# A change to a kernel

A Trainium2 kernel in raw Bass. Each change is traced through the code before it is run; then its result is given, and at the end why.

## The inputs

From the reference program:

~~~python
kernel_name = 'mk_gnn_preln_d1_gnn_r8_00ccca'
_drawn_inputs = setup_inputs
def setup_inputs(seed: int=0):
    np.random.seed(seed)
    _w = jnp.asarray
    def _rec_inputs():
        import jax
        import jax.numpy as jnp
        _gk = jax.random.key(seed)
        x = -0.0003713 + 1 * jax.random.normal(jax.random.fold_in(_gk, 1), (6250, 256), jnp.float32)
        _s = jax.random.randint(jax.random.fold_in(_gk, 2), (50000,), 0, 6250, jnp.int32)
        _d = jax.random.randint(jax.random.fold_in(_gk, 3), (50000,), 0, 6250, jnp.int32)
        _loop = jnp.arange(6250, dtype=jnp.int32)
        src = jnp.concatenate([_s, _d, _loop])
        dst = jnp.concatenate([_d, _s, _loop])
        _o = jnp.argsort(dst, stable=True)
        src = src[_o]
        dst = dst[_o]
        edge_attr_64 = -9.77346e-05 + 0.999888 * jax.random.normal(jax.random.fold_in(_gk, 12), (106250, 64), jnp.float32)
        return (x, src, dst, edge_attr_64)
    x, src, dst, edge_attr_64 = _rec_inputs()
    def _L0_gnn_setup():
        import jax, jax.numpy as jnp
        import numpy as np
        ALPHA = 0.2
        key = jax.random.key(seed)
        ks = jax.random.split(key, 6)
        N, E, F_IN, F_OUT, E_DIM = (6250, 100000, 256, 256, 64)
        h = jax.random.normal(ks[0], (N, F_IN), dtype=jnp.float32)
        e_feat = jax.random.normal(ks[1], (E, E_DIM), dtype=jnp.float32)
        W = jax.random.normal(ks[2], (F_OUT, F_IN), dtype=jnp.float32) * (1.0 / np.sqrt(F_IN))
        A = jax.random.normal(ks[3], (1, 2 * F_OUT + E_DIM), dtype=jnp.float32) * 0.05
        src = jax.random.randint(ks[4], (E,), 0, N, dtype=jnp.int32)
        dst = jax.random.randint(ks[5], (E,), 0, N, dtype=jnp.int32)
        return {'h': h, 'e_feat': e_feat, 'W': W, 'A': A, 'src': src, 'dst': dst}
    _L0_gnn_all = _L0_gnn_setup()
    _L0_gnn_in = {k: v for k, v in _L0_gnn_all.items() if k in ('W', 'A')}
    del _L0_gnn_all
    return {'x': x, 'src': src, 'dst': dst, 'edge_attr_64': edge_attr_64, 'L0_gnn_W': _L0_gnn_in['W'], 'L0_gnn_A': _L0_gnn_in['A']}
def setup_inputs(seed=0):
    import zlib
    import numpy as np
    out = dict(_drawn_inputs(seed))
    spreads = {}
    factors = {}
    for name, (base, spread) in spreads.items():
        noise = np.random.default_rng([zlib.crc32(name.encode()), seed]).standard_normal(out[name].shape)
        drawn = base * np.exp(spread * noise) if base else spread * noise
        out[name] = jnp.asarray(drawn.astype(out[name].dtype))
    for name, factor in factors.items():
        out[name] = (out[name] * factor).astype(out[name].dtype)
    return out
~~~

## The kernel

This version passes the check below. Parts that the changes do not touch are left out, as marked.

~~~python
from contextlib import ExitStack
import concourse.bass as bass
from concourse import mybir
from concourse.alu_op_type import AluOpType as ALU
ACT = mybir.ActivationFunctionType
F32 = mybir.dt.float32
BF16 = mybir.dt.bfloat16
I32 = mybir.dt.int32
I16 = mybir.dt.int16
AX = mybir.AxisListType
SLOPE = 0.2
EPS = 1e-5
BIG = 2.0 ** 100
TINY = 1e-30
UNROLL = 4
HALO = 64
SHARED = 6
PAD_NODE = 10 ** 6
def on_row(table, index_column):
    return dict(in_=table, in_offset=bass.IndirectOffsetOnAxis(ap=index_column, axis=0), out_offset=None)
class Step:
    def __init__(self, c, i=None):
        self.c, self.i = c, i
    def times(self, m, add=0):
        rest = m * self.c + add
        if self.i is None:
            return rest
        assert rest >= 0, "a wait's value stays above zero"
        return UNROLL * m * self.i + rest
    def turns(self, n, d=0):
        rest = (self.c + d) // n
        return rest if self.i is None else UNROLL // n * self.i + rest
    def plus(self, d):
        return Step(self.c + d, self.i)
def wait(engine, semaphore, value):
    if not isinstance(value, int) or value > 0:
        engine.wait_ge(semaphore, value)
def gnn_kernel(nc, x, src, dst, edge_attr, W, A, out):
    N, F = x.shape
    E, FE = edge_attr.shape
    WN = CH = 125
    NW, NC = N // WN, E // CH
    assert N == NW * WN and E == NC * CH and F == 256
    KF = F // 128
    ONE, S, ROW = F, F + 1, F + 2
# ... lines 46 to 51 left out
    assert ON_PE == 2 * NP
    ST = F + 3
    G = NC // NW
    NB = NW + 1
    FRONT = 192
    PADDED = FRONT + CH * (NB * G - 2) + CH + HALO
    BACK = PADDED - FRONT - E
    BACK_ROWS = next(r for r in (16, 15, 14, 13, 12, 11, 10, 9, 8) if BACK % r == 0 and BACK // r + FRONT // 16 <= 256)
    EP = E // CH
    assert FRONT >= CH + HALO
    src_rows = src.rearrange("(b c p) -> c b p", b=10, p=CH)
    dst_rows = dst.rearrange("(b c p) -> c b p", b=10, p=CH)
    RB = NC // 10
# ... lines 65 to 71 stand in the diff
        def sb(name, shape, dt, where=top):
            return where.enter_context(nc.sbuf_tensor(name, shape, dt))
        def ps(name, shape, where=top):
            return where.enter_context(nc.psum_tensor(name, shape, F32))
        def sem(name, where=top):
            return where.enter_context(nc.semaphore(name))
# ... lines 78 to 83 left out
        rel_all = sb("rel_all", [CH, NB * G], F32)
        flag = sb("flag", [1, 1], I32)
        ae_bc = sb("ae_bc", [WN, FE], F32)
        WT = sb("WT", [128, KF, F], F32)
        ident = sb("ident", [128, 128], F32)
        with ExitStack() as ctx:
# ... lines 90 to 92 left out
            a_col = sb("a_col", [128, 2 * KF], F32, ctx)
            a_rep = sb("a_rep", [128, 2 * KF, WN], F32, ctx)
            ones = sb("ones", [128, WN], F32, ctx)
            uv_col = sb("uv_col", [128, KF, 2], F32, ctx)
# ... lines 97 to 104 left out
            rest = sb("rest", [WN, 2, NW], F32, ctx)
            rows = sb("rows", [RB, 2, 10, CH], I32, ctx)
            rows_f = sb("rows_f", [RB, 2, 10, CH], F32, ctx)
            first_node = sb("first_node", [CH, NB, G], I32, ctx)
# ... lines 109 to 115 stand in the diff
            line16 = sb("line16", [CH, EP], I16, ctx)
            rise = sb("rise", [CH, 2, EP], F32, ctx)
            low = sb("low", [CH, 6], F32, ctx)
            bad = sb("bad", [CH, 8], F32, ctx)
            bad_row = sb("bad_row", [1, 2], F32, ctx)
            turn_ps = ps("turn_ps", [128, NP + 1, 512], ctx)
            dots_ps = ps("dots_ps", [WN, ON_PE, 2], ctx)
            wt_ps = ps("wt_ps", [128, KF * F], ctx)
            uv_bc_ps = ps("uv_bc_ps", [WN, 2, F], ctx)
            small_ps = ps("small_ps", [128, 512], ctx)
            uv_ps = small_ps[:, 0:2 * KF]
# ... lines 127 to 161 left out
            pads_made = sem("pads_made", ctx)
            pads_out = sem("pads_out", ctx)
# ... lines 164 to 177 left out
            with nc.Block() as block:
                @block.sync
                def _(sp):
# ... lines 181 to 190 left out
                    for p, n in ((0, FRONT_P), (FRONT_P, CH - 1 - FRONT_P)):
                        sp.dma_start(line[p:p + n, :], bass.AP(tensor=dst.tensor, offset=dst.offset + EP * p,
                                                               ap=[[EP, n], [1, EP + HALO]])).then_inc(line_in, 16)
                    sp.dma_start(line[CH - 1:CH, 0:EP], dst[E - EP:E].rearrange("(p k) -> p k", p=1)).then_inc(line_in, 16)
                    line_of = lambda a: a.rearrange("(p k) -> p k", p=CH)
# ... lines 196 to 213 stand in the diff
                    for p, n in ((0, FRONT_P), (FRONT_P, WN - FRONT_P)):
                        sp.dma_start(table_tiles[p:p + n, NW - NT:NW - NT + ON_PE, :],
                                     hs[p:p + n, (NS - 1) % NH, 0:ON_PE, :]).then_inc(last_out, 16)
                    sp.wait_ge(line16_out, 16)
                    sp.wait_ge(last_out, 32)
                @block.gpsimd
                def _(pool):
                    nc.gpsimd.memset(ident[:], 0.0).then_inc(ident_made, 1)
                    pool.wait_ge(ident_made, 1)
# ... lines 223 to 229 stand in the diff
                    nc.gpsimd.iota(first_node[:], pattern=[[WN, NB], [0, G]], base=0,
                                   channel_multiplier=0).then_inc(iotas, 1)
                    nc.gpsimd.iota(node_i[:], pattern=[[WN, NW + 3]], base=-WN, channel_multiplier=1).then_inc(iotas, 1)
                    nc.gpsimd.iota(iota_i[:], pattern=[[1, 3 * WN]], base=-WN, channel_multiplier=0).then_inc(iotas, 1)
# ... lines 234 to 236 left out
                    for s in range(2):
                        pool.wait_ge(rows_in[s], 32)
                        nc.gpsimd.tensor_copy(rows_f[:, s], rows[:, s]).then_inc(rows_cast[s], 1)
                    def one(k):
                        h = k.c % NH
                        for j, (t0, t1, ready, value) in enumerate((
                                (0, ON_PE, s_kept, k.times(1, 1)),
                                (ON_PE, NT, dots_made, k.times(2 * ON_DVE, 2 * ON_DVE)))):
                            if k.c == NS - 1 and ready is s_kept:
# ... lines 246 to 264 left out
                def _(pe):
                    pe.wait_ge(ident_made, 2)
                    pe.wait_ge(weights_in, 48)
                    for f in range(KF):
                        for c in range(KF):
                            mm = nc.tensor.matmul(uv_ps[:, 2 * f:2 * f + 2], w_sb[:, c, 128 * f:128 * f + 128],
                                                  a_col[:, c::KF], start=(c == 0), stop=(c == KF - 1))
                    mm.then_inc(uv_summed, 1)
                    for s in range(2):
                        pe.wait_ge(a_rep_made, KF * (s + 1))
                        for c in range(KF):
                            mm = nc.tensor.matmul(uv_bc_ps[:, s, :], a_rep[:, KF * s + c, :], w_sb[:, c, :],
                                                  start=(c == 0), stop=(c == KF - 1))
                    mm.then_inc(uv_bc_summed, 1)
                    for a in range(KF):
                        for b in range(KF):
                            at = 128 * (KF * a + b)
                            mm = nc.tensor.transpose(wt_ps[:, at:at + 128], w_sb[:, b, 128 * a:128 * a + 128], ident[:])
                    mm.then_inc(wt_turned, 1)
                    def turn(k, q):
                        wait(pe, h_made, k.times(NT, 2 * q + 2))
                        for t in range(2):
                            for f in range(KF):
                                at = WN * (KF * t + f)
                                mm = nc.tensor.transpose(turn_ps[:, q, at:at + WN],
                                                         hs[:, k.c % NH, 2 * q + t, 128 * f:128 * f + 128],
                                                         ident[0:WN, 0:WN])
                        mm.then_inc(h_turned, 1)
                    def dots(k, q):
# ... lines 294 to 296 left out
                        for t in range(2):
                            for f in range(KF):
                                mm = nc.tensor.matmul(dots_ps[:, 2 * q + t, :], hT[:, q, t, f, :], uv_col[:, f, :],
                                                      start=(f == 0), stop=(f == KF - 1))
                        if q == NP - 1:
                            mm.then_inc(dots_done, 1)
                    pe.wait_ge(uv_kept, 1)
                    def turn_rows():
                        pe.wait_ge(wt_kept, 1)
                        pe.wait_ge(uv_bc_kept, 1)
                        for q in range(4):
                            pe.wait_ge(rows_cast[q // 2], 1)
                            for b in range(5):
                                mm = nc.tensor.transpose(turned_rows[q][0:CH, RB * b:RB * b + RB],
                                                         rows_f[:, q // 2, 5 * (q % 2) + b, :], ident[0:RB, 0:RB])
                            mm.then_inc(rows_turned, 1)
# ... lines 313 to 324 left out
                    nc.tensor.transpose(bad_ps, bad[:, 6:7], ident[0:CH, 0:CH]).then_inc(bad_turned, 1)
                @block.scalar
                def _(act):
                    act.dma_start(w_sb[:], W.rearrange("(c p) i -> p c i", p=128)).then_inc(weights_in, 16)
                    act.dma_start(a_col[:], A[0, 0:2 * F].rearrange("(c p) -> p c", p=128), allow_slow_non_contiguous=True).then_inc(weights_in, 16)
                    act.dma_start(ae_bc[:], A[0, 2 * F:2 * F + FE].partition_broadcast(WN)).then_inc(weights_in, 16)
                    for s, listed in ((0, src_rows), (1, dst_rows)):
                        for p, n in ((0, RB_P), (RB_P, RB - RB_P)):
                            act.dma_start(rows[p:p + n, s], listed[p:p + n]).then_inc(rows_in[s], 16)
# ... lines 334 to 336 left out
                    def relu(k, j):
                        h = k.c % 2
                        if j == 0:
                            wait(act, shift_made, k.times(1, 1))
                            for part in range(2):
                                wait(act, table_out[k.c % NH][part], 16 * (k.c // NH))
# ... lines 343 to 345 left out
                    def move(k, q):
                        wait(act, h_turned, k.times(NP, q + 1))
                        nc.scalar.copy(hT[:, q].rearrange("p t f n -> p (t f n)"),
                                       turn_ps[:, q, 0:2 * KF * WN]).then_inc(hT_kept, 1)
                    def one(k):
# ... lines 351 to 363 left out
                        nc.scalar.copy(hs[:, k.c % NH, 0:ON_PE, S], dots_ps[:, :, 0]).then_inc(s_kept, 1)
                        nc.scalar.copy(d_all[:, bass.ds(k.times(NT), ON_PE)], dots_ps[:, :, 1]).then_inc(dots_free, 1)
# ... lines 366 to 374 left out
                    nc.scalar.copy(WT[:].rearrange("p a f -> p (a f)"), wt_ps[:]).then_inc(wt_kept, 1)
# ... lines 376 to 382 left out
                def _(dve):
                    links = 9
                    def dot(k, j, s):
# ... lines 386 to 390 left out
                        nc.vector.tensor_tensor_reduce(junk[:, s, :], hs[:, k.c % NH, ON_PE + j, 0:F], uv_bc[:, s, :],
                                                       1.0, 0.0, ALU.mult, ALU.add, kept).then_inc(dots_made, 1)
                    def edges():
# ... lines 394 to 410 left out
                        for n, (m, a) in enumerate(((-1, -WN), (-1, 0), (1, 1 - WN), (1, 1 - 2 * WN), (-1, 0), (-1, 1))):
                            nc.vector.tensor_scalar(bad[:, n:n + 1], low[:, n:n + 1], float(m), float(a), ALU.mult,
                                                    ALU.add).then_inc(lows, 1)
                        dve.wait_ge(lows, 12)
                        nc.vector.tensor_reduce(bad[:, 6:7], bad[:, 0:6], AX.X, ALU.max).then_inc(bads, 3)
                    def normal(k, dots_of=None):
# ... lines 417 to 420 left out
                        for j in range(NT):
                            if j % GRP == 0:
                                wait(dve, x_in[h][j // GRP], 32 * k.turns(2, 2))
# ... lines 424 to 443 left out
                        nc.vector.tensor_scalar(nt["var"][:], nt["sq_all"][:], 1.0 / F, EPS, ALU.mult,
                                                ALU.add).then_inc(var_made, 1)
# ... lines 446 to 462 left out
                        nc.vector.scalar_tensor_tensor(out=shift[:, h], in0=nt["sum"][:], scalar=-0.5,
                                                       in1=rstd[:, h], op0=ALU.mult,
                                                       op1=ALU.mult).then_inc(shift_made, 1)
                        assert n[0] == links
                    nc.vector.memset(line[96:CH, EP:EP + HALO], PAD_NODE).then_inc(line_set, 1)
# ... lines 468 to 507 left out
        sorted_path(nc, shared)
        general_path(nc, shared)
def sorted_path(nc, g):
# ... lines 511 to 517 stand in the diff
        "WN", "CH", "NW", "NC", "NB", "G", "F", "FE", "KF", "ROW", "S", "FRONT"))
    GE = G * CH
    WIDE = CH + 2 * HALO
    LEFT, RIGHT = SHARED + 1, SHARED - 1
    chunk_list = ([(-1, G - RIGHT + b) for b in range(RIGHT)] + [(0, b) for b in range(G)]
                  + [(1, b) for b in range(LEFT)])
    PER_WINDOW = len(chunk_list)
    parts = [range(0, 6), range(6, 12), range(12, 17), range(17, 22), range(22, PER_WINDOW)]
    EARLY = 4
    assert RIGHT + G == 22
    def in_window(w, n):
        kb, b = chunk_list[n]
        if w.i is not None:
            return True
        return 0 <= G * (w.c + kb) - 1 + b < NC
    with ExitStack() as ctx:
        def sb(name, shape, dt):
            return ctx.enter_context(nc.sbuf_tensor(name, shape, dt))
        def ps(name, shape):
            return ctx.enter_context(nc.psum_tensor(name, shape, F32))
        def sem(name):
            return ctx.enter_context(nc.semaphore(name))
        FULL = 128
        rows = sb("gathered_rows", [FULL, UNROLL, G, ROW], F32)
        index = sb("index", [FULL, UNROLL, G], I32)
# ... lines 543 to 550 stand in the diff
        d_dst = sb("d_dst", [CH, G], F32)
# ... lines 552 to 558 stand in the diff
        both = sb("both", [CH, 2, G], F32)
        leaky = sb("leaky", [CH, 2, G], F32)
        below = sb("below", [CH, G], F32)
        ex = sb("ex", [CH, 2, G], F32)
# ... lines 563 to 565 left out
        agg = sb("agg", [WN, F], F32)
        aggT = sb("aggT", [128, KF, WN], F32)
        o = sb("o", [WN, 2, F], F32)
        acc = ps("acc", [WN, 2, 512])
# ... lines 570 to 577 stand in the diff
        index_cleared = sem("index_cleared")
        gathered = [sem(f"gathered{s}") for s in range(UNROLL)]
# ... lines 580 to 597 stand in the diff
        ex_made = sem("ex_made")
        rel_kept = sem("rel_kept")
        wts_made = sem("wts_made")
        wts_used = sem("wts_used")
        den_made = sem("den_made")
        agg_made = sem("agg_made")
        agg_turned = sem("agg_turned")
        aggT_kept = sem("aggT_kept")
        z_made = sem("z_made")
        o_made = sem("o_made")
# ... lines 608 to 610 left out
        def steps(engine, one):
            turns = (NW - 2) // UNROLL - 1
            for c in range(UNROLL):
# ... lines 614 to 619 left out
        def has(k, d, n):
            return k.i is not None or 0 <= k.c + d < n
# ... lines 622 to 627 left out
        with nc.Block() as block:
            @block.sync
            def _(sp):
                def load(k):
                    h = k.c % 2
                    edges = k.times(GE)
                    wait(sp, prepared, k.times(1, -1))
                    if has(k, 0, NW):
                        for p, n in ((0, FRONT_P), (FRONT_P, CH - FRONT_P)):
                            sp.dma_start(ef[p:p + n, h], edge_attr[bass.ds(edges, GE), :].rearrange(
                                "(g p) c -> p g c", p=CH)[p:p + n]).then_inc(loaded[h], 16)
                    sp.dma_start(dst_bc[:, h], dst16_pad[bass.ds(edges, GE)].partition_broadcast(128)
                                 ).then_inc(loaded[h], 16)
                    sp.dma_start(dst_wide[:, h], wide_rows(dst_pad, k)).then_inc(loaded[h], 16)
                def wide_rows(padded, k):
                    at = padded[bass.ds(k.times(GE, FRONT - CH - HALO), (G - 1) * CH + WIDE)]
                    return bass.AP(tensor=at.tensor, offset=at.offset, ap=[[CH, G], [1, WIDE]])
                def one(k):
# ... lines 646 to 657 stand in the diff
                        for p, n in ((0, FRONT_P), (FRONT_P, WN - FRONT_P)):
                            sp.dma_start(out[bass.ds(w.times(WN, p), n), :], o[p:p + n, h]).then_inc(stored[h], 16)
                def body():
                    load(Step(0))
                    load(Step(1))
# ... lines 663 to 667 left out
            def _(pool):
                def one(k):
                    s = k.c % UNROLL
                    if not has(k, 0, NW):
# ... lines 672 to 675 left out
                    for j in range(G):
                        pool.indirect_dma_start(out=rows[:, s, j, :],
                                                **on_row(table, index[:, s, j:j + 1])).then_inc(gathered[s], 16)
                def body():
                    nc.gpsimd.memset(index[:], 0).then_inc(index_cleared, 1)
                    pool.sem_inc(slot_free, UNROLL)
# ... lines 682 to 684 left out
            def _(pe):
                def targets(k):
                    h = k.c % 2
                    wait(pe, is_dst_made, k.times(1, 1))
                    wait(pe, d_kept, k.times(1, -1))
                    here = [b for b in range(G) if k.i is not None or k.c < 2 or G * k.c - 1 + b < NC]
                    for b in here:
                        hot = [(is_dst[:, CH * b:CH * b + CH], 1)]
# ... lines 693 to 697 left out
                        for n, (one_hot, w) in enumerate(hot):
                            mm = nc.tensor.matmul(d_ps[:, h, 3 * b:3 * b + 3], one_hot, d3_now[:, h, w, :],
                                                  start=(n == 0), stop=(n == len(hot) - 1))
                    mm.then_inc(d_summed, 1)
                def sums(w, part):
                    mine = [n for n in parts[part] if in_window(w, n)]
                    if mine:
                        wait(pe, wts_made, w.times(5, part))
                    first = next(n for n in range(PER_WINDOW) if in_window(w, n))
                    last = max(n for n in range(PER_WINDOW) if in_window(w, n))
                    for n in mine:
                        kb, b = chunk_list[n]
                        chunk = G * (w.c + kb) - 1 + b
                        mm = nc.tensor.matmul(acc[:, w.c % 2, 0:F + 1], wts[:, n, :],
                                              rows[0:CH, chunk // G % UNROLL, chunk % G, 0:F + 1],
                                              start=(n == first), stop=(n == last))
                    if mine:
                        mm.then_inc(wts_used, 1)
# ... lines 716 to 760 stand in the diff
                if_sorted(pe, body)
            @block.scalar
            def _(act):
                def indices(k):
                    nc.scalar.copy(index[0:CH, k.c % UNROLL, :], src_all[:, bass.ds(k.times(G), G)]).then_inc(index_made, 1)
                def one(k):
# ... lines 767 to 779 stand in the diff
                        nc.scalar.mul(agg[:], acc[:, h, 0:F], den[:, 1:2]).then_inc(agg_made, 1)
                        wait(act, agg_turned, k.times(1, -1))
                        wait(act, z_made, k.times(1, -2))
                        nc.scalar.copy(aggT[:].rearrange("p k n -> p (k n)"),
                                       aggT_ps[:].rearrange("p k n -> p (k n)")).then_inc(aggT_kept, 1)
                    if has(k, 0, NB):
                        wait(act, below_made, k.times(1, 1))
                        nc.scalar.activation(ex[:, h, :], below[:], ACT.Exp).then_inc(ex_made, 1)
                def body():
                    act.wait_ge(index_cleared, 1)
                    indices(Step(0))
                    indices(Step(1))
                    steps(act, one)
# ... lines 793 to 799 stand in the diff
                        dve.wait_ge(loaded[h], 16 * n_loads * k.turns(2, 2))
                    else:
                        dve.wait_ge(loaded[h], 16 * (n_loads * k.turns(2) + 2))
                    wait(dve, d_summed, k.times(1))
                    for to, of, w in ((slice(0, GE), slice(0, GE), 1),
                                      (slice(GE, GE + LEFT * CH), slice(0, LEFT * CH), 0),
                                      (slice(GE + LEFT * CH, None), slice(GE - RIGHT * CH, GE), 2)):
# ... lines 807 to 822 stand in the diff
                    dve.sem_inc(prepared, 1)
                def weights(w, part):
                    mine = [n for n in parts[part] if in_window(w, n)]
                    if not mine:
                        return
                    wait(dve, wts_used, w.times(5, part - 5) if w.i is not None or w.c else 0)
                    for n in mine:
                        kb, b = chunk_list[n]
                        h = (w.c + kb) % 2
                        at = WN * (1 - kb)
                        ins = nc.vector.tensor_scalar(wts[:, n, :], iota[:, at:at + WN], rel[:, h, b:b + 1],
                                                      ex[:, h, b:b + 1], ALU.is_equal, ALU.mult)
# ... lines 835 to 872 stand in the diff
                        dve.wait_ge(leaky_made, k.times(1, 1))
                        nc.vector.tensor_tensor(below[:], leaky[:, 0], leaky[:, 1], ALU.subtract).then_inc(below_made, 1)
                        dve.wait_ge(ex_made, k.times(1, 1))
# ... lines 876 to 893 stand in the diff
def general_path(nc, g):
    x_all, d_all, ae_bc, WT, ident, flag = (g[k] for k in ("x_all", "d_all", "ae_bc", "WT", "ident", "flag"))
    table, state, src, dst, edge_attr, out = (g[k] for k in ("table", "state", "src", "dst", "edge_attr", "out"))
    S, WN, CH, NW, NC, F, FE, KF, ROW, ST, N = (g[k] for k in ("S", "WN", "CH", "NW", "NC", "F", "FE", "KF", "ROW", "ST", "N"))
    DEN, MAX, DCOL = F, F + 1, F + 2
    with ExitStack() as ctx:
        def sb(name, shape, dt):
            return ctx.enter_context(nc.sbuf_tensor(name, shape, dt))
        def ps(name, shape):
            return ctx.enter_context(nc.psum_tensor(name, shape, F32))
        def sem(name):
            return ctx.enter_context(nc.semaphore(name))
# ... lines 906 to 910 left out
        ef = sb("g_ef", [CH, FE], F32)
# ... lines 912 to 919 left out
        row = sb("row", [CH, 2, CH], F32)
# ... lines 921 to 930 left out
        agg = sb("g_agg", [WN, F], F32)
        aggT = sb("g_aggT", [128, KF, WN], F32)
        ob = sb("g_ob", [WN, F], F32)
        aggT_ps = ps("g_aggT_ps", [128, KF, WN])
        z_ps = ps("g_z_ps", [WN, F])
# ... lines 936 to 938 left out
        gathered = sem("g_gathered")
# ... lines 940 to 950 left out
        agg_made = sem("g_agg_made")
        agg_turned = sem("g_agg_turned")
        aggT_kept = sem("g_aggT_kept")
        z_made = sem("g_z_made")
# ... lines 955 to 965 left out
        with nc.Block() as block:
            @block.sync
            def _(sp):
                def body():
# ... lines 970 to 975 left out
                    def load(c):
                        sp.dma_start(si[:], src[bass.ds(CH * c, CH)].rearrange("(p a) -> p a", a=1)).then_inc(loaded, 16)
                        sp.dma_start(di[:], dst[bass.ds(CH * c, CH)].rearrange("(p a) -> p a", a=1)).then_inc(loaded, 16)
                        sp.dma_start(ef[:], edge_attr[bass.ds(CH * c, CH), :]).then_inc(loaded, 16)
# ... lines 980 to 986 left out
                    with sp.Fori(0, NW) as w:
                        sp.wait_ge(ob_made, w + 1)
                        sp.dma_start(st[:], state[bass.ds(WN * w, WN), :]).then_inc(state_in, 16)
                        sp.wait_ge(ob_made, w + 2)
                        sp.dma_start(out[bass.ds(WN * w, WN), :], ob[:]).then_inc(stored, 16)
# ... lines 992 to 994 left out
            def _(pool):
                def body():
# ... lines 997 to 1001 left out
                    with pool.Fori(0, NC) as c:
                        pool.wait_ge(loaded, 48 * c + 48)
                        pool.sem_inc(pool_at, 1)
                        pool.indirect_dma_start(out=hg[:], **on_row(table, si[:])).then_inc(gathered, 16)
                        pool.indirect_dma_start(out=sg[:], **on_row(state, di[:])).then_inc(gathered, 16)
# ... lines 1007 to 1013 left out
            def _(pe):
                def body():
                    with pe.Fori(0, NC) as c:
                        pe.wait_ge(rep_made, 2 * c + 2)
                        for s in range(2):
                            mm = nc.tensor.transpose(row_ps[:, s, :], rep[:, s, :], ident[0:CH, 0:CH])
                        mm.then_inc(rows_turned, 1)
                        pe.wait_ge(wt_made, c + 1)
                        nc.tensor.matmul(sum_ps[:], wt[:], hg[:, 0:F + 1], start=True, stop=True).then_inc(summed, 1)
                    with pe.Fori(0, NW) as w:
                        pe.wait_ge(agg_made, w + 1)
                        for k in range(KF):
                            mm = nc.tensor.transpose(aggT_ps[:, k, :], agg[:, 128 * k:128 * k + 128], ident[0:WN, 0:WN])
                        mm.then_inc(agg_turned, 1)
                        pe.wait_ge(aggT_kept, w + 1)
                        for k in range(KF):
                            mm = nc.tensor.matmul(z_ps[:], aggT[:, k, :], WT[:, k, :], start=(k == 0), stop=(k == KF - 1))
                        mm.then_inc(z_made, 1)
                if_unsorted(pe, body)
            @block.scalar
            def _(act):
                def body():
# ... lines 1036 to 1038 left out
                    with act.Fori(0, NW) as w:
                        act.wait_ge(agg_turned, w + 1)
                        nc.scalar.copy(aggT[:].rearrange("p k n -> p (k n)"),
                                       aggT_ps[:].rearrange("p k n -> p (k n)")).then_inc(aggT_kept, 1)
                if_unsorted(act, body)
            @block.vector
            def _(dve):
                def body():
# ... lines 1047 to 1049 left out
                    nc.vector.memset(first[:, :, MAX], -BIG).then_inc(v, 1)
                    dve.wait_ge(v, 3)
                    dve.wait_ge(made, 2)
                    with dve.Fori(0, 5) as b:
                        dve.wait_ge(first_out, 16 * b + 16)
                        nc.vector.tensor_copy(first[:, :, DCOL], d_all[:, bass.ds(10 * b, 10)]).then_inc(first_ready, 1)
                    with dve.Fori(0, NC) as c:
# ... lines 1057 to 1061 left out
                        dstf, ee, r, lg, l, mx, m_new, twice = (col[:, i:i + 1] for i in range(8))
                        dve.wait_ge(loaded, 48 * c + 48)
                        dve.wait_ge(gathered, 32 * c + 32)
# ... lines 1065 to 1070 left out
                        nc.vector.tensor_scalar(rep[:, 0, :], ones[:], dstf, None, ALU.mult).then_inc(rep_made, 1)
# ... lines 1072 to 1121 left out
~~~

## The check

Each version is built for the chip and then run in the instruction-level simulator with its race detector on. The run must end, and the outputs must be finite and agree with the reference within bounds. A version can fail by a data race, a semaphore race, a deadlock, NaN or inf, wrong values, a read of memory that it has not written, or a refusal by the build. The simulator fills memory that was never written with NaN and refuses most reads of bytes that still belong to an earlier tile.

## Change 1, to the kernel above

~~~diff
--- before.py
+++ after.py
@@ -65,7 +65,6 @@
     RB_P = RB // 16 * 16
     dst_pad = nc.dram_tensor("dst_pad", (PADDED,), I32).ap()
     dst16_pad = nc.dram_tensor("dst16_pad", (NB * G * CH,), I16).ap()
-    r_pad = nc.dram_tensor("r_pad", (PADDED,), F32).ap()
     table = nc.dram_tensor("node_table", (N, ROW), F32).ap()
     state = nc.dram_tensor("node_state", (N, ST), F32).ap()
     with ExitStack() as top:
@@ -109,7 +108,6 @@
             node_i = sb("node_i", [WN, NW + 3], I32, ctx)
             iota_i = sb("iota_i", [CH, 3 * WN], I32, ctx)
             pad_i = sb("pad_i", [16, 256], I32, ctx)
-            pad_f = sb("pad_f", [16, 256], F32, ctx)
             pad_16 = sb("pad_16", [G, CH], I16, ctx)
             line = sb("line", [CH, EP + HALO], I32, ctx)
             line_f = sb("line_f", [CH, EP + HALO], F32, ctx)
@@ -196,18 +194,16 @@
                     back = lambda a: a[FRONT + E:PADDED].rearrange("(p k) -> p k", p=BACK_ROWS)
                     front = lambda a: a[0:FRONT].rearrange("(p k) -> p k", p=16)
                     sp.dma_start(line_of(dst_pad[FRONT:FRONT + E]), line_of(dst)).then_inc(pads_out, 16)
-                    sp.wait_ge(pads_made, 4)
+                    sp.wait_ge(pads_made, 3)
                     fc, bc = FRONT // 16, BACK // BACK_ROWS
                     sp.dma_start(front(dst_pad), pad_i[:, 0:fc]).then_inc(pads_out, 16)
                     sp.dma_start(back(dst_pad), pad_i[0:BACK_ROWS, fc:fc + bc]).then_inc(pads_out, 16)
-                    sp.dma_start(front(r_pad), pad_f[:, 0:fc]).then_inc(pads_out, 16)
-                    sp.dma_start(back(r_pad), pad_f[0:BACK_ROWS, 0:bc]).then_inc(pads_out, 16)
                     sp.dma_start(dst16_pad[0:CH].rearrange("(p k) -> p k", p=1), pad_16[0:1, :]).then_inc(pads_out, 16)
                     sp.dma_start(dst16_pad[CH + E:].rearrange("(p k) -> p k", k=CH), pad_16[1:G, :]).then_inc(pads_out, 16)
                     load(2)
                     for k in range(3, NS):
                         load(k)
-                    sp.wait_ge(pads_out, 16 * 7)
+                    sp.wait_ge(pads_out, 16 * 5)
                     sp.wait_ge(line16_made, 1)
                     sp.dma_start(line_of(dst16_pad[CH:CH + E]), line16[:]).then_inc(line16_out, 16)
                     sp.wait_ge(s_kept, NS)
@@ -223,7 +219,6 @@
                     nc.gpsimd.affine_select(out=ident[:], in_=ident[:], compare_op=ALU.not_equal, fill=1.0, base=0,
                                             pattern=[[-1, 128]], channel_multiplier=1).then_inc(ident_made, 1)
                     nc.gpsimd.memset(pad_i[:], PAD_NODE).then_inc(iotas, 1)
-                    nc.gpsimd.memset(pad_f[:], 0.0).then_inc(pads_made, 1)
                     nc.gpsimd.memset(pad_16[:], -1).then_inc(pads_made, 1)
                     pool.wait_ge(iotas, 1)
                     nc.gpsimd.memset(pad_i[:, 0:FRONT // 16], -PAD_NODE).then_inc(pads_made, 2)
@@ -511,7 +506,7 @@
     x_all, d3, node_id, iota, ae_bc, WT, ident = (g[k] for k in (
         "x_all", "d3", "node_id", "iota", "ae_bc", "WT", "ident"))
     src_all, rel_all, flag = (g[k] for k in ("src_all", "rel_all", "flag"))
-    table, dst_pad, dst16_pad, r_pad = (g[k] for k in ("table", "dst_pad", "dst16_pad", "r_pad"))
+    table, dst_pad, dst16_pad = (g[k] for k in ("table", "dst_pad", "dst16_pad"))
     FRONT_P = g["FRONT_P"]
     edge_attr, out = (g[k] for k in ("edge_attr", "out"))
     WN, CH, NW, NC, NB, G, F, FE, KF, ROW, S, FRONT = (g[k] for k in (
@@ -543,8 +538,7 @@
         ef = sb("ef", [CH, 2, G, FE], F32)
         ef_a = sb("ef_a", [CH, G, FE], F32)
         ee = sb("ee", [CH, 2, G], F32)
-        r = sb("r", [CH, 2, G], F32)
-        r_row = sb("r_row", [G, 2, CH], F32)
+        r = sb("r", [CH, 2, G + 2], F32)
         dst_bc = sb("dst_bc", [128, 2, GE], I16)
         is_dst = sb("is_dst", [WN, GE + (LEFT + RIGHT) * CH], BF16)
         d3_now = sb("d3_now", [WN, 2, 3, 3], BF16)
@@ -552,7 +546,6 @@
         dst_wide = sb("dst_wide", [G, 2, WIDE], I32)
         fall = sb("fall", [G, WIDE - 1], F32)
         cut = sb("cut", [G, 2, WIDE - 1], F32)
-        r_wide = sb("r_wide", [G, 2, WIDE], F32)
         fwd = sb("fwd", [G, WIDE], F32)
         bwd = sb("bwd", [G, WIDE], F32)
         top = sb("top", [G, CH], F32)
@@ -570,8 +563,11 @@
         z_ps = ps("z_ps", [WN, F])
         aggT_ps = ps("aggT_ps", [128, KF, WN])
         d_ps = ps("d_ps", [CH, 2, 512])
-        r_ps = ps("r_ps", [G, CH])
-        both_ps = ps("both_ps", [CH, 2, G])
+        turn_bank = ps("turn_bank", [CH, 512])
+        three_ps = turn_bank[0:G, 0:3 * CH]
+        wide_ps = three_ps[:, CH - HALO:2 * CH + HALO]
+        top_ps = turn_bank[:, 3 * CH:3 * CH + G]
+        ae_ps = ps("ae_ps", [CH, FE])
         loaded = [sem(f"loaded{h}") for h in range(2)]
         prepared = sem("prepared")
         index_made = sem("index_made")
@@ -580,18 +576,19 @@
         slot_free = sem("slot_free")
         ef_a_made = sem("ef_a_made")
         ee_made = sem("ee_made")
+        ae_kept = sem("ae_kept")
+        r_cleared = sem("r_cleared")
         r_made = sem("r_made")
-        r_turned = sem("r_turned")
-        r_row_made = sem("r_row_made")
-        r_out = [sem(f"r_out{h}") for h in range(2)]
-        r_wide_in = [sem(f"r_wide_in{h}") for h in range(2)]
+        r_passed = sem("r_passed")
+        wide_turned = sem("wide_turned")
         is_dst_made = sem("is_dst_made")
         d_summed = sem("d_summed")
         d_kept = sem("d_kept")
         fall_made = sem("fall_made")
         scanned = sem("scanned")
         top_made = sem("top_made")
-        both_turned = sem("both_turned")
+        top_turned = sem("top_turned")
+        near_made = sem("near_made")
         both_made = sem("both_made")
         leaky_made = sem("leaky_made")
         below_made = sem("below_made")
@@ -646,12 +643,6 @@
                     h = k.c % 2
                     if has(k, 2, NB):
                         load(k.plus(2))
-                    if has(k, 0, NB):
-                        wait(sp, both_turned, k.times(1, -1))
-                        wait(sp, r_out[h], 16 * k.turns(2, 2) if has(k, 0, NW) else 0)
-                        if not has(k, 0, NW):
-                            sp.wait_ge(r_out[1 - h], 16 * k.turns(2, 1))
-                        sp.dma_start(r_wide[:, h], wide_rows(r_pad, k)).then_inc(r_wide_in[h], 16)
                     if has(k, -2, NW):
                         w = k.plus(-2)
                         wait(sp, o_made, k.times(1, -1))
@@ -716,45 +707,54 @@
                     if part == 0 and mine:
                         pe.wait_ge(wts_used, w.times(5, 0))
                         pe.sem_inc(slot_free, 1)
+                def wide(k):
+                    h = k.c % 2
+                    if has(k, 0, NW):
+                        wait(pe, r_made, k.times(1, 1))
+                    wait(pe, r_passed, k.times(1))
+                    wait(pe, both_made, k.times(1))
+                    for n in range(3):
+                        mm = nc.tensor.transpose(three_ps[:, CH * n:CH * n + CH], r[:, h, n:n + G], ident[0:CH, 0:CH])
+                    mm.then_inc(wide_turned, 1)
+                def turn_agg(k):
+                    wait(pe, agg_made, k.times(1, 1))
+                    wait(pe, aggT_kept, k.times(1))
+                    for c in range(KF):
+                        mm = nc.tensor.transpose(aggT_ps[:, c, :], agg[:, 128 * c:128 * c + 128], ident[0:WN, 0:WN])
+                    mm.then_inc(agg_turned, 1)
+                def outer(k):
+                    wait(pe, aggT_kept, k.times(1, 1))
+                    wait(pe, o_made, k.times(1))
+                    for c in range(KF):
+                        mm = nc.tensor.matmul(z_ps[:], aggT[:, c, :], WT[:, c, :], start=(c == 0), stop=(c == KF - 1))
+                    mm.then_inc(z_made, 1)
                 def one(k):
                     w = k.plus(-1)
-                    if has(k, 0, NW):
-                        wait(pe, r_made, k.times(1, 1))
-                        wait(pe, r_row_made, k.times(1))
-                        nc.tensor.transpose(r_ps[:], r[:, k.c % 2, :], ident[0:CH, 0:CH]).then_inc(r_turned, 1)
+                    last = k.i is None and k.c == NB - 1
+                    if last:
+                        wide(k)
                     if has(k, -1, NW):
                         wait(pe, agg_made, k.times(1, -2))
                         sums(w, 0)
+                        sums(w, 1)
                     if has(k, -2, NW):
-                        wait(pe, agg_made, k.times(1, -1))
-                        wait(pe, aggT_kept, k.times(1, -2))
-                        for c in range(KF):
-                            mm = nc.tensor.transpose(aggT_ps[:, c, :], agg[:, 128 * c:128 * c + 128],
-                                                     ident[0:WN, 0:WN])
-                        mm.then_inc(agg_turned, 1)
+                        turn_agg(k.plus(-2))
                     if has(k, -1, NW):
-                        sums(w, 1)
+                        sums(w, 2)
+                    if has(k, -2, NW):
+                        outer(k.plus(-2))
+                    if has(k, 0, NB) and not last:
+                        wide(k)
+                    if has(k, -1, NW):
+                        sums(w, 3)
                     if has(k, 0, NB):
                         wait(pe, top_made, k.times(1, 1))
-                        wait(pe, both_made, k.times(1))
                         pe.sem_inc(pe_at, 1)
-                        nc.tensor.transpose(both_ps[:, 0, :], r_wide[:, k.c % 2, HALO:HALO + CH], ident[0:G, 0:G])
-                        nc.tensor.transpose(both_ps[:, 1, :], top[:], ident[0:G, 0:G]).then_inc(both_turned, 1)
-                    if has(k, -2, NW):
-                        wait(pe, aggT_kept, k.times(1, -1))
-                        wait(pe, o_made, k.times(1, -2))
-                        for c in range(KF):
-                            mm = nc.tensor.matmul(z_ps[:], aggT[:, c, :], WT[:, c, :], start=(c == 0),
-                                                  stop=(c == KF - 1))
-                        mm.then_inc(z_made, 1)
+                        nc.tensor.transpose(top_ps, top[:], ident[0:G, 0:G]).then_inc(top_turned, 1)
                     if has(k, 1, NB):
                         targets(k.plus(1))
-                    late = 2 if k.i is not None or k.c < NB - 2 else 3
-                    if has(k, -1, NW) and late == 3:
-                        sums(w, 2)
                     if has(k, -1, NW):
-                        for part in range(late, 5):
-                            sums(w, part)
+                        sums(w, 4)
                 def body():
                     targets(Step(0))
                     steps(pe, one)
@@ -767,13 +767,6 @@
                     h = k.c % 2
                     if has(k, 2, NW):
                         indices(k.plus(2))
-                    if has(k, 0, NW):
-                        wait(act, r_turned, k.times(1, 1))
-                        wait(act, r_out[h], 16 * k.turns(2))
-                        nc.scalar.copy(r_row[:, h, :], r_ps[:]).then_inc(r_row_made, 1)
-                        wait(act, r_row_made, k.times(1, 1))
-                        act.dma_start(r_pad[bass.ds(k.times(GE, FRONT), GE)].rearrange("(g p) -> g p", p=CH),
-                                      r_row[:, h, :]).then_inc(r_out[h], 16)
                     if has(k, -2, NW):
                         wait(act, den_made, k.times(2, -2))
                         wait(act, agg_turned, k.times(1, -2))
@@ -793,7 +786,7 @@
                 if_sorted(act, body)
             @block.vector
             def _(dve):
-                def prepare(k):
+                def hot(k):
                     h = k.c % 2
                     n_loads = 4
                     if has(k, 0, NW):
@@ -807,16 +800,17 @@
                         nc.vector.tensor_scalar(is_dst[:, to], dst_bc[0:WN, h, of],
                                                 node_id[:, bass.ds(k.times(1, w), 1)], None, ALU.is_equal)
                     nc.vector.tensor_copy(d3_now[:, h], d3[:, bass.ds(k.times(1), 3), :]).then_inc(is_dst_made, 1)
+                def edge_terms(k):
+                    h = k.c % 2
                     wait(dve, fall_made, k.times(2))
                     nc.vector.tensor_tensor(fall[:], dst_wide[:, h, 0:WIDE - 1], dst_wide[:, h, 1:WIDE],
                                             ALU.subtract).then_inc(fall_made, 1)
+                    if has(k, 0, NW):
+                        nc.vector.tensor_tensor(ef_a[:], ef[:, h], ae_ps[:].unsqueeze(1).broadcast_to([CH, G, FE]),
+                                                ALU.mult).then_inc(ef_a_made, 1)
                     dve.wait_ge(fall_made, k.times(2, 1))
                     nc.vector.tensor_scalar(cut[:, h, :], fall[:], BIG, None, ALU.mult).then_inc(fall_made, 1)
-                def edge_terms(k):
-                    h = k.c % 2
                     if has(k, 0, NW):
-                        nc.vector.tensor_tensor(ef_a[:], ef[:, h], ae_bc[:].unsqueeze(1).broadcast_to([CH, G, FE]),
-                                                ALU.mult).then_inc(ef_a_made, 1)
                         dve.wait_ge(ef_a_made, k.times(1, 1))
                         nc.vector.tensor_reduce(ee[:, h, :], ef_a[:], AX.X, ALU.add).then_inc(ee_made, 1)
                     dve.wait_ge(fall_made, k.times(2, 2))
@@ -835,38 +829,42 @@
                     ins.then_inc(wts_made, 1)
                 def one(k):
                     h = k.c % 2
-                    if has(k, 0, NW):
-                        s = k.c % UNROLL
-                        dve.wait_ge(gathered[s], 16 * G * k.turns(UNROLL, UNROLL))
-                        dve.wait_ge(ee_made, k.times(1, 1))
-                        nc.vector.tensor_tensor(r[:, h, :], rows[0:CH, s, :, S], ee[:, h, :], ALU.add).then_inc(r_made, 1)
                     if has(k, -2, NW):
                         dve.wait_ge(wts_used, k.times(5, -6))
                         nc.vector.tensor_scalar(den[:, 0:1], acc[:, h, F:F + 1], TINY, None, ALU.max).then_inc(den_made, 1)
                         dve.wait_ge(den_made, k.times(2, -3))
                         nc.vector.reciprocal(den[:, 1:2], den[:, 0:1]).then_inc(den_made, 1)
-                    if has(k, 1, NB):
-                        prepare(k.plus(1))
                     if has(k, 0, NB):
                         dve.wait_ge(d_summed, k.times(1, 1))
                         nc.vector.tensor_reduce(d_dst[:], d_ps[:, h, 0:3 * G].rearrange("p (g c) -> p g c", c=3), AX.X, ALU.add).then_inc(d_kept, 1)
                         wait(dve, wts_made, k.times(5, -2))
                         nc.vector.tensor_copy(rel[:, h, :], rel_all[:, bass.ds(k.times(G), G)]).then_inc(rel_kept, 1)
+                    if has(k, 1, NB):
+                        hot(k.plus(1))
+                    if has(k, 0, NW):
+                        s = k.c % UNROLL
+                        dve.wait_ge(gathered[s], 16 * G * k.turns(UNROLL, UNROLL))
+                        dve.wait_ge(ee_made, k.times(1, 1))
+                        nc.vector.tensor_tensor(r[:, h, 2:G + 2], rows[0:CH, s, :, S], ee[:, h, :],
+                                                ALU.add).then_inc(r_made, 1)
+                        dve.wait_ge(r_made, k.times(1, 1))
+                        nc.vector.tensor_copy(r[:, 1 - h, 0:2], r[:, h, G:G + 2]).then_inc(r_passed, 1)
                     if has(k, 0, NB):
-                        dve.wait_ge(r_wide_in[h], 16 * k.turns(2, 2))
-                        dve.wait_ge(fall_made, k.times(2, 2))
+                        wait(dve, r_passed, k.times(1))
+                        dve.wait_ge(d_kept, k.times(1, 1))
+                        nc.vector.tensor_tensor(both[:, 0, :], r[:, h, 1:G + 1], d_dst[:], ALU.add).then_inc(near_made, 1)
+                        dve.wait_ge(wide_turned, k.times(1, 1))
                         nc.vector.tensor_tensor_scan(fwd[:, 1:HALO + CH], cut[:, h, 0:HALO + CH - 1],
-                                                     r_wide[:, h, 1:HALO + CH], -BIG, ALU.add, ALU.max)
+                                                     wide_ps[:, 1:HALO + CH], -BIG, ALU.add, ALU.max)
                         nc.vector.tensor_tensor_scan(bwd[:, WIDE - 2:HALO - 1:-1], cut[:, h, WIDE - 2:HALO - 1:-1],
-                                                     r_wide[:, h, WIDE - 2:HALO - 1:-1], -BIG, ALU.add,
+                                                     wide_ps[:, WIDE - 2:HALO - 1:-1], -BIG, ALU.add,
                                                      ALU.max).then_inc(scanned, 1)
                         dve.wait_ge(scanned, k.times(1, 1))
                         nc.vector.tensor_tensor(top[:], fwd[:, HALO:HALO + CH], bwd[:, HALO:HALO + CH],
                                                 ALU.max).then_inc(top_made, 1)
-                        dve.wait_ge(both_turned, k.times(1, 1))
-                        dve.wait_ge(d_kept, k.times(1, 1))
-                        nc.vector.tensor_tensor(both[:], both_ps[:], d_dst[:].unsqueeze(1).broadcast_to([CH, 2, G]),
-                                                ALU.add).then_inc(both_made, 1)
+                        dve.wait_ge(top_turned, k.times(1, 1))
+                        nc.vector.tensor_tensor(both[:, 1, :], top_ps, d_dst[:], ALU.add).then_inc(both_made, 1)
+                        dve.wait_ge(near_made, k.times(1, 1))
                         dve.wait_ge(both_made, k.times(1, 1))
                         nc.vector.scalar_tensor_tensor(out=leaky[:], in0=both[:], scalar=SLOPE, in1=both[:],
                                                        op0=ALU.mult, op1=ALU.max).then_inc(leaky_made, 1)
@@ -876,18 +874,22 @@
                         dve.wait_ge(rel_kept, k.times(1, 1))
                     if has(k, -1, NW):
                         weights(k.plus(-1), EARLY)
+                    if has(k, 0, NW):
+                        for part in range(EARLY):
+                            weights(k, part)
                     if has(k, -2, NW):
                         dve.wait_ge(z_made, k.times(1, -1))
                         wait(dve, stored[h], 32 * k.turns(2, -2))
                         nc.vector.tensor_tensor(o[:, h, :], z_ps[:], x_all[:, bass.ds(k.times(1, -2), 1), :]
                                                 .rearrange("p a f -> p (a f)"), ALU.add).then_inc(o_made, 1)
-                    if has(k, 0, NW):
-                        for part in range(EARLY):
-                            weights(k, part)
                     if has(k, 1, NB):
                         edge_terms(k.plus(1))
                 def body():
-                    prepare(Step(0))
+                    nc.vector.tensor_copy(ae_ps[:], ae_bc[:]).then_inc(ae_kept, 1)
+                    nc.vector.memset(r[:], 0.0).then_inc(r_cleared, 1)
+                    dve.wait_ge(ae_kept, 1)
+                    dve.wait_ge(r_cleared, 1)
+                    hot(Step(0))
                     edge_terms(Step(0))
                     steps(dve, one)
                 if_sorted(dve, body)
~~~

### Trace

1. Hunks in order.
- `r_pad` (DRAM) and `pad_f` (SBUF) go. So do their two pad DMAs and one memset: `pads_made` 4→3, `pads_out` 7→5.
- The `sorted_path` unpack drops `r_pad`. `r` grows to `[CH, 2, G + 2]`; `r_row` and `r_wide` go.
- PSUM: `r_ps` and `both_ps` become `turn_bank` (views `three_ps`, `wide_ps`, `top_ps`) and `ae_ps`.
- Semaphores: `ae_kept`, `r_cleared`, `r_passed`, `wide_turned`, `top_turned`, `near_made` replace `r_turned`, `r_row_made`, `r_out`, `r_wide_in`, `both_turned`.
- SP loses the `r_wide` load. PE gets `wide`, `turn_agg`, `outer` and a new order. ACT loses the `r_row` block.
- DVE: `prepare` is split into `hot` and `edge_terms`. `one` is reordered, and `body` gains a copy and a memset.

2. Constants: NW=50, NC=850, G=17, NB=51, GE=2125, LEFT=7, RIGHT=5, WIDE=253, 29 chunks per window.
Pads: `pad_16` gives 1 and `pad_i` gives 2, so 3 matches. DMAs are dst, front, back and two of dst16, so 5 matches.
The dictionary `shared` is in left-out lines, so whether it names `r_pad` cannot be read.

3. PSUM space. acc takes 2 banks, z 1, aggT 1 and d 2, then `turn_bank` takes 2048 bytes (1) and `ae_ps` 256 bytes (1): eight. The old list had `r_ps` and `both_ps` in the last two places, also eight. SBUF shrinks by `r_row` and `r_wide` against two columns per half of `r`.

4. Does `wide_ps` hold the old values? Its columns run from 61 to 314, width 253 = WIDE.
`dst_wide` row g starts at edge GE*k−CH−HALO+CH*g, so its centre is chunk 17k−1+g.
Column c of `r[:, h]` is chunk 17k−2+c, because `r[:, h, 2:G + 2]` takes the chunks of step k and `r[:, 1 - h, 0:2], r[:, h, G:G + 2]` hands on the last two.
Transpose n puts chunk 17k−2+n+g at columns 125n: left, centre, right. `r[:, h, 1:G + 1]` is the centre, as `near` needs.

5. The ends. At k=0, columns 0 and 1 are zero from `nc.vector.memset(r[:], 0.0)`, replacing the zero front pad.
At k=50 there is no new r. h=0, columns 0:2 came from step 49, and columns 2: are stale from step 48.
Does stale data leak? Chunk 850 onward has dst PAD_NODE, so `fall` at the seam is about −994000 and `cut` about −1.3e36, finite in fp32; the maximum cannot cross. Rows g≥1 are pads that `in_window` rejects (849+b<850 only for b=0). Their `below` is at most 0, since top includes the centre itself, so exp stays finite.

6. Reads of `r` by PE. `wide(0)` waits `r_made` 1; that increment follows `dve.wait_ge(r_cleared, 1)`, so the memset is covered. `wide(k)` waits `r_passed` k, the handover from step k−1. For k=50 that is 50, and steps 0 to 49 give exactly 50.
Overwrites: step k writes columns 2: of half h, last read by `wide(k-2)`, and columns 0:2 of half 1−h, last read by `wide(k-1)`. DVE waited `wide_turned` k in step k−1, which covers both. `near` readers are covered by `near_made`.

7. Bank sharing in `turn_bank`. The PSUM page says a TensorE write and a VectorE read in one bank and quadrant collide even at disjoint columns.
The scans read `wide_ps`; PE next writes `top_ps` only after `top_made`, which follows `dve.wait_ge(scanned, ...)`. DVE reads `top_ps` with `.then_inc(both_made, 1)`, and the next `wide` has `wait(pe, both_made, k.times(1))`. The two sides alternate. A cleared written-bit does no harm, as that page says data stays, and no transpose here accumulates.

8. `ae_ps`: DVE alone writes it (fp32) and reads it, after `ae_kept`. The multiply takes one PSUM input beside `ef`. Each scan takes `cut` from SBUF and `wide_ps` from PSUM; `top_ps` meets SBUF `d_dst`. The limit of one PSUM tensor input holds. All start at partition 0.

9. Split of `prepare`. `edge_terms(k+1)` now reads `dst_wide` after `hot(k+1)`, which waited `loaded`. The removed `fall_made` wait before the scans is still met: `dve.wait_ge(fall_made, k.times(2, 2))` closes `edge_terms` before `prepared` rises. `ef` was consumed by `ef_a_made`, so SP's `load(k+2)`, waiting `prepared` k+1, cannot overtake its readers.
`fall` and `cut` reuse: `fall_made` 2k, and `scanned` from step k−2.

10. What did the removed ACT waits protect? `indices(k+2)` overwrites index slot (k+2)%4 without a wait; gather k−2 read it. The old `r_turned` wait implied that gather was over. Is there another? ACT's `one(k-1)` ends by waiting `below_made` k. DVE makes that after step k−1's wait on `gathered`, itself after step k−2's. For k=2, slot 0: `below_made` 2 covers gather 0. Ordered.

11. PE order at a middle step, k=10: sums(9,0), sums(9,1), turn_agg(8), sums(9,2), outer(8), wide(10), sums(9,3), top, targets(11), sums(9,4).
Window 0 part 0 is empty, so weights of window w part p bring `wts_made` to 5w+p, as PE waits. Parts 0 to 3 of window 9 came in DVE step 9.
turn_agg needs `agg_made` 9: ACT after `den_made` 18; DVE den waits `wts_used` 44 = 5·8+4, done in PE step 9. outer needs `aggT_kept` 9 and `o_made` 8, from step 9.
DVE then does d_dst, hot(11), r(10), near, and waits `wide_turned` 11, which needs nothing later from DVE. top, both, leaky, below and exp follow. weights(9,4) needs `wts_used` 49−5=44; weights(10,0..3) need sums(9,0..3), all ahead of PE's blocking waits on this step's weights. targets(11) needs `is_dst_made` 12, from hot(11), already issued. No cycle.

12. Ends of that order. At k=50 `last` moves `wide` first; its waits are 50 and 50, both from step 49. sums(49,4) has only n=22. At k=51, den waits 249 = 5·50−1, then turn_agg(49) and outer(49) run. In the loop `plus(-2).times(1)` leaves c−2, no smaller than the `times(1, -2)` it replaces.

13. Other reuse. `rel[:, h]` is written after `wts_made` 5k−2, the last weights of step k−1. `d_dst` moved earlier, but its readers ended at `both_made` k. A `rows` slot is freed after sums part 0; the `r` read of it ended before `r_made`, which PE waited in `wide`. `top` reuse is held by `top_turned`.

14. Weighing. Nothing found fails on the printed lines. The riskiest new access is the shared `turn_bank`, closed by `wait(pe, both_made, k.times(1))` and the `top_made` wait; next is the unguarded index copy, closed by `below_made`. The left-out contents of `shared` remain a small doubt. The forecast is a pass.

Verdict before the run: it passes the check (chance of passing: 86 in 100).

### Result

The version passed the check. It also gave the right result on a Trainium2 chip.

## Why change 1 passed

A near version failed with a data race:

~~~text
PsumBankConflict: PSUM bank conflict (core 0): PE WRITE(turn_bank) and the earlier PE WRITE(turn_bank) both use PSUM bank 6, partitions 0-31, and nothing orders them: the earlier instruction is PE instruction #183 and engine PE is only synchronized with PE instructions through #182. PSUM collision: two Tensor Engine matmuls from different row tiles (stationary operands at SBUF partitions 64 and 0, tiling mode 64x128) write the same PSUM bank quadrant (partitions 0-16 and 0-16) without ordering. The PE array runs different row tiles of one tiling mode concurrently; on trn2 this is NRT error 1004 (PSUM_COLLISION) at 4 or more fp32 columns per matmul and silently wrong sums at 1-2 columns.
[cut]
~~~

From that version to this one:

~~~diff
--- before.py
+++ after.py
@@ -14,5 +14,5 @@
 TINY = 1e-30
 UNROLL = 4
-HALO = 61
+HALO = 64
 SHARED = 6
 PAD_NODE = 10 ** 6
@@ -59,5 +59,5 @@
     BACK_ROWS = next(r for r in (16, 15, 14, 13, 12, 11, 10, 9, 8) if BACK % r == 0 and BACK // r + FRONT // 16 <= 256)
     EP = E // CH
-    assert FRONT >= CH + HALO and CH - HALO == 64
+    assert FRONT >= CH + HALO
     src_rows = src.rearrange("(b c p) -> c b p", b=10, p=CH)
     dst_rows = dst.rearrange("(b c p) -> c b p", b=10, p=CH)
@@ -565,6 +565,7 @@
         d_ps = ps("d_ps", [CH, 2, 512])
         turn_bank = ps("turn_bank", [CH, 512])
-        wide_ps = turn_bank[0:G, 0:WIDE]
-        top_ps = turn_bank[:, 256:256 + G]
+        three_ps = turn_bank[0:G, 0:3 * CH]
+        wide_ps = three_ps[:, CH - HALO:2 * CH + HALO]
+        top_ps = turn_bank[:, 3 * CH:3 * CH + G]
         ae_ps = ps("ae_ps", [CH, FE])
         loaded = [sem(f"loaded{h}") for h in range(2)]
@@ -713,8 +714,7 @@
                     wait(pe, r_passed, k.times(1))
                     wait(pe, both_made, k.times(1))
-                    nc.tensor.transpose(wide_ps[:, 0:HALO], r[64:CH, h, 0:G], ident[64:CH, 64:CH])
-                    nc.tensor.transpose(wide_ps[:, HALO:HALO + CH], r[:, h, 1:G + 1], ident[0:CH, 0:CH])
-                    nc.tensor.transpose(wide_ps[:, HALO + CH:WIDE], r[0:HALO, h, 2:G + 2],
-                                        ident[0:HALO, 0:HALO]).then_inc(wide_turned, 1)
+                    for n in range(3):
+                        mm = nc.tensor.transpose(three_ps[:, CH * n:CH * n + CH], r[:, h, n:n + G], ident[0:CH, 0:CH])
+                    mm.then_inc(wide_turned, 1)
                 def turn_agg(k):
                     wait(pe, agg_made, k.times(1, 1))
~~~

The riskiest place is three unsynchronised PE transposes into one PSUM bank. The PSUM page says different row tiles may not access one bank at the same time and software must prevent it; MATMULs completing in program order does not lift that.

Here every transpose in `wide` reads `r[:, h, n:n + G]` with `ident[0:CH, 0:CH]`. The stationary operand starts at partition 0 and spans 125 partitions, so all three use one full-height tile. The halo is cut afterwards by `wide_ps = three_ps[:, CH - HALO:2 * CH + HALO]`, columns 61 to 314 of 375.

The near version transposed only the halo rows: `r[64:CH, h, 0:G]` and `r[0:HALO, h, 2:G + 2]`, both 61 rows, at partitions 64 and 0. The message gives those starts, mode 64x128 and output partitions 0-16 (`G` = 17), so the pair is likely that first and third transpose. A full-height transpose between them did not order them for the checker.

The shorter `top` transpose shares the bank too, but `top_made` (behind `wide_turned` through the scans) precedes it, and `both_made` holds the next `wide` until it has been read.

The trace in hindsight. The forecast was right, but the trace did not weigh PE against PE. Step 7 decided it: `top_made` and `both_made` order PE and VectorE on `turn_bank`, and they also order the `top` transpose against `wide`. It never asked whether the three transposes inside `wide` use one row tile; the equal `ident[0:CH, 0:CH]` closes that.

Step 11 has one slip: "`aggT_kept` 9 and `o_made` 8, from step 9". `o_made` 8 is from step 9, but `aggT_kept` 9 comes from ACT in step 10, after `turn_agg(8)`; no cycle follows.

Step 2 left `shared` open because its lines are left out; the pass settles that the build needs nothing more there. Step 10 found the unguarded index copy ordered through `below_made`, and the simulator run agrees, for the schedule run.

To carry over. When partial-height transposes or matmuls are put into one PSUM bank, compare the start partition and height of each stationary operand: different row tiles of one tiling mode writing one bank and quadrant need a wait or an explicit drain between them, even for disjoint columns.
